# A change to a kernel

A Trainium2 kernel in raw Bass. Each change is traced through the code before it is run; then its result is given, and at the end why.

## The inputs

From the reference program:

~~~python
kernel_name = 'mk_conv_preact_d4_conv_nhwc384_d2d9ba'
~~~

The reference program's inputs, by name, type and shape:

~~~text
x: float32 [8, 8, 11, 384]
L0_conv_knowledge_mask: complex64 [8, 11, 384, 384]
L0_conv_polarization: float32 [8]
L0_conv_gauss_mean: float32 [8]
L0_conv_gauss_std: float32 [8]
L1_conv_knowledge_mask: complex64 [8, 11, 384, 384]
L1_conv_polarization: float32 [8]
L1_conv_gauss_mean: float32 [8]
L1_conv_gauss_std: float32 [8]
L2_conv_knowledge_mask: complex64 [8, 11, 384, 384]
L2_conv_polarization: float32 [8]
L2_conv_gauss_mean: float32 [8]
L2_conv_gauss_std: float32 [8]
L3_conv_knowledge_mask: complex64 [8, 11, 384, 384]
L3_conv_polarization: float32 [8]
L3_conv_gauss_mean: float32 [8]
L3_conv_gauss_std: float32 [8]
~~~

## The kernel

This version passes the check below. Parts that the changes do not touch are left out, as marked.

~~~python
import numpy as np
import concourse.bass as bass
import concourse.mybir as mybir
from contextlib import ExitStack
F32 = mybir.dt.float32
ALU = mybir.AluOpType
ACT = mybir.ActivationFunctionType
AX = mybir.AxisListType
B, N, C, S = 8, 8, 11, 384
LAYERS = 4
P = 128
BI = B * N
HALF = S // 2 + 1
REST = HALF - P
SCH = S // P
# ... lines 16 to 22 stand in the diff
TINY = 1e-17
GN_EPS = 1e-5
TWO_PI_HI = 6.28125
TWO_PI_LO = 2 * np.pi - 6.28125
ROUND = 12582912.0
COLS = {}
_at = 0
for _name, _n in (("ident", P), ("fold", P), ("samebatch", P), ("rows2", P), ("groupmean", BI),
                  ("pick16", 2 * B), ("spread8", P), ("onehot", N), ("rb", 2 * B), ("ones16", 2 * B)):
    COLS[_name] = (_at, _n)
    _at += _n
NCONST = _at
def constants():
# ... lines 36 to 39 left out
    ri, b, i = np.meshgrid(np.arange(2), np.arange(B), np.arange(N), indexing="ij")
    ri, b, i = ri.ravel(), b.ravel(), i.ravel()
    rb = np.repeat(np.arange(2), B), np.tile(np.arange(B), 2)
    put("ident", np.eye(P))
    put("fold", np.block([[np.eye(BI), -np.eye(BI)], [-np.eye(BI), np.eye(BI)]]))
    put("samebatch", (b[:BI, None] == b[None, :]) * 1.0)
    put("rows2", np.tile(np.eye(BI), (1, 2)))
    put("groupmean", (b[:BI, None] == b[None, :BI]) / (N * C * GE))
# ... lines 48 to 50 left out
    put("rb", np.eye(2 * B))
    put("ones16", np.ones((1, 2 * B)))
    s = np.arange(S)
    ang = 2 * np.pi * ((s[:, None] * s[None, :]) % S) / S
    dft = np.stack([np.cos(ang), -np.sin(ang)], 1).reshape(SCH, P, 2, S).transpose(1, 0, 2, 3)
    w = np.where((s == 0) | (s == S // 2), 1.0, 2.0)[:, None, None] / (S * N)
    inv = np.stack([np.cos(ang), -np.sin(ang)], 1) * w
    idft = np.zeros((P, 2, 2, S))
    idft[:, 0] = inv[:P]
    idft[P - REST:, 1] = inv[P:HALF]
    f = np.float32
    return (t.astype(f), np.ascontiguousarray(dft.reshape(P, -1)).astype(f),
            np.ascontiguousarray(idft.reshape(P, -1)).astype(f))
def smear_layers(nc, x, masks, pols, means, stds, const_d, dft_d, idft_d, out):
    ctx = ExitStack()
    with ctx:
        def sb(name, *shape):
            return ctx.enter_context(nc.sbuf_tensor(name, list(shape), F32))
        def ps(name, *shape):
            return ctx.enter_context(nc.psum_tensor(name, list(shape), F32))
        def sem(name):
            return ctx.enter_context(nc.semaphore(name))
        raw = sb("raw", P, RAW, SCH, 2 * S)
        squares = sb("squares", P, SCH, 2 * S)
        qsum = sb("qsum", P, SCH, S)
        wT = sb("wT", P, 4, SCH, S)
        expT = sb("expT", P, 2, SCH, S)
        kmax = sb("kmax", P, 4, SCH)
        negk = sb("negk", P, 4, SCH)
        zsum = sb("zsum", P, 4, SCH)
# ... lines 81 to 87 stand in the diff
        acc = sb("acc", P, 2, HALF)
        tmrow = sb("tmrow", 2 * B, N, HALF)
# ... lines 90 to 115 stand in the diff
        tiny2 = sb("tiny2", P, 1)
        gneps = sb("gneps", P, 1)
        pcol0 = sb("pcol0", N, 3, LAYERS)
        prow0 = sb("prow0", 1, 3, LAYERS, N)
        pcol = sb("pcol", P, 5, LAYERS)
        prow = sb("prow", 2 * B, 5, LAYERS, N)
        ptmp = sb("ptmp", P, 2, LAYERS * N)
        lcol = sb("lcol", P, 3)
        lrow = sb("lrow", 2 * B, 3, N)
        QT = ps("QT", P, SCH, 512)
        PA = ps("PA", P, 1024)
        PB = ps("PB", P, 1024)
        X = ps("X", P, 512)
        def con(name, rows):
            a, n = COLS[name]
            return cst[0:rows, a:a + n]
        ident = con("ident", P)
        SM = X[:, 0:HALF]
        TM = X[0:2 * B, SLOT:SLOT + HALF]
        raw_loaded = [sem(f"raw_loaded{k}") for k in range(RAW)]
        consts_loaded = sem("consts_loaded")
# ... lines 137 to 146 left out
        szT_ready = sem("szT_ready")
        szb_ready = sem("szb_ready")
        szrow_ready = sem("szrow_ready")
# ... lines 150 to 152 left out
        Et_ready = sem("Et_ready")
        smtm_ready = sem("smtm_ready")
        prod_ready = sem("prod_ready")
        tmrow_ready = sem("tmrow_ready")
        acc_done = sem("acc_done")
        Et_re_ready = sem("Et_re_ready")
# ... lines 159 to 168 left out
        centred_sq = sem("centred_sq")
        vtot_ready = sem("vtot_ready")
        var_psum = sem("var_psum")
        rstd_ready = sem("rstd_ready")
        dchot_ready = sem("dchot_ready")
        nb_psum = sem("nb_psum")
        corr_ready = sem("corr_ready")
        mix_exp = sem("mix_exp")
        mix_ready = sem("mix_ready")
        xn_ready = sem("xn_ready")
        xT_psum = sem("xT_psum")
        xT_ready = sem("xT_ready")
# ... lines 181 to 186 stand in the diff
        Yt_ready = sem("Yt_ready")
        y_psum = sem("y_psum")
        x_kept = sem("x_kept")
        pool_gate = sem("pool_gate")
        dve_gate = sem("dve_gate")
        x_final = sem("x_final")
        stored = sem("stored")
        class Tally:
            def __init__(self, per_layer, per_c):
                self.per_layer, self.per_c, self.n, self.base = per_layer, per_c, 0, 0
            def layer(self, l):
                if isinstance(self.base, int):
                    self.start = self.base + self.n
                self.base, self.n = l * (self.per_layer + C * self.per_c) + self.start, 0
            def channel(self, c):
                assert self.n == self.per_layer, (self.n, self.per_layer)
                self.base, self.n = self.base + self.per_layer + c * self.per_c, 0
            def end(self):
                assert self.n == self.per_c, (self.n, self.per_c)
# ... lines 206 to 212 stand in the diff
            return n + 1
        def wait(eng, s, value):
            if not isinstance(value, int) or value > 0:
                eng.wait_ge(s, value)
        def prologue(step):
            for g in range(-AHEAD, 0):
                step(0, g)
        block = ctx.enter_context(nc.Block())
        @block.sync
        def _(eng):
            def load(l, n, j, t):
                eng.dma_start(raw[:, j % RAW, :, :],
                              masks[l][j, n].rearrange("(m p) f -> p m f", p=P)).then_inc(raw_loaded[j % RAW], 16)
            for s in from_one:
# ... lines 227 to 233 stand in the diff
                for l in range(LAYERS):
                    eng.dma_start(pcol0[:, k, l:l + 1], par[l].rearrange("(i o) -> i o", o=1)).then_inc(consts_loaded, 16)
                    eng.dma_start(prow0[:, k, l, :], par[l].rearrange("(o i) -> o i", o=1)).then_inc(consts_loaded, 16)
            eng.dma_start(dft[:, :, :, :].rearrange("p a b s -> p (a b s)"), dft_d).then_inc(consts_loaded, 16)
            eng.dma_start(idft[:, :, :, :].rearrange("p a b s -> p (a b s)"), idft_d).then_inc(consts_loaded, 16)
            for j in range(4, RAW):
                load(0, 0, j, j)
            for l in range(LAYERS):
                with eng.Fori(1 if l == 0 else 0, C) as n:
                    it = n + l * C
                    for j in range(N):
                        eng.wait_ge(Et_ready, past((it - 1) * N + j + 1))
                        load(l, n, j, 0)
# ... lines 247 to 254 stand in the diff
        N_CONST_LOADS = 4 + 2 * 3 * LAYERS
        @block.scalar
        def _(eng):
            eng.preload_act_table_set("natural_log_exp_and_others")
            eng.wait_ge(consts_loaded, 16 * N_CONST_LOADS)
            eng.wait_ge(memset_done, 1)
            eng.wait_ge(trig_in, 1)
            eng.activation(pcol[:, 3:5, :], ptmp[:, 0:2, 0:LAYERS], ACT.Sin).then_inc(trig_out, 1)
            eng.wait_ge(trig_in, 2)
            eng.activation(prow[:, 3:5, :, :].rearrange("p a l i -> p a (l i)"), ptmp[0:2 * B, :, :],
                           ACT.Sin).then_inc(trig_out, 1)
            eng.preload_act_table_set("natural_log_exp_and_others")
            def take_squares(t, j):
                eng.wait_ge(raw_loaded[j % RAW], (t - (j % RAW)) * 2 + 16)
                wait(eng, qsum_ready, t)
                eng.activation(squares[:, :, :], raw[:, j % RAW, :, :], ACT.Square).then_inc(squares_ready, 1)
            def inverse_magnitude(t, j):
                eng.wait_ge(qT_ready, t + 1)
                wait(eng, Et_ready, past(t - 3))
                w = wT[:, j % 4, :, :]
                eng.activation(w, QT[:, :, 0:S], ACT.Ln, bias=tiny2[:, 0:1]).then_inc(ln_done, 1)
                eng.wait_ge(ln_done, t + 1)
                eng.activation(w, w, ACT.Exp, scale=-0.5).then_inc(rinv_ready, 1)
            def exponentials(t, j):
                eng.wait_ge(negk_ready, t + 1)
                for k in range(SCH):
# ... lines 281 to 305 stand in the diff
            prologue(step)
            with eng.Fori(0, LAYERS) as l:
                eng.wait_ge(mean_psum, l + 1)
                eng.activation(mean[:, :], PA[0:BI, 0:G], ACT.Copy).then_inc(mean_ready, 1)
# ... lines 310 to 316 stand in the diff
                eng.activation(rstd[:, :], rstd[:, :], ACT.Exp, scale=-0.5).then_inc(rstd_ready, 1)
                eng.wait_ge(corr_ready, l + 1)
                eng.activation(mixcol[:, :, :], mixcol[:, :, :], ACT.Square).then_inc(act_done, 1)
                eng.activation(mixrow[:, :, :, :], mixrow[:, :, :, :], ACT.Square).then_inc(act_done, 1)
# ... lines 321 to 335 stand in the diff
            def sum_squares(t):
                eng.wait_ge(squares_ready, t + 1)
                wait(eng, qT_ready, t)
                v = squares[:, :, :].rearrange("p m (t r) -> p m t r", r=2)
                eng.tensor_tensor(qsum[:, :, :], v[:, :, :, 0], v[:, :, :, 1], ALU.add).then_inc(qsum_ready, 1)
            def weights(t, j):
# ... lines 342 to 383 stand in the diff
                k = in_.shape[0]
                return eng.transpose(out, in_, cst[0:k, 0:k])
            eng.wait_ge(consts_loaded, 16 * N_CONST_LOADS)
            eng.matmul(PA[:, 0:3 * LAYERS], con("spread8", N), pcol0[:, :, :], start=True, stop=True)
            eng.matmul(PA[0:2 * B, 64:64 + 3 * LAYERS * N], con("ones16", 1), prow0[:, :, :, :],
                       start=True, stop=True).then_inc(params_ready, 1)
            def rows_of_sz(t):
                eng.wait_ge(szT_ready, t + 1)
                eng.wait_ge(Et_re_ready, t + 1)
                for u in range(2):
                    for k, n in ((0, P), (1, REST)):
                        last = turn(PA[:, u * HALF + k * P:u * HALF + k * P + n], szx[0:n, k, (1 - u) * BI:(3 - u) * BI])
                last.then_inc(szb_ready, 1)
            def transpose_squares(t):
                eng.wait_ge(qsum_ready, t + 1)
                wait(eng, kmax_done, t)
                for k in range(SCH):
                    for m in range(SCH):
                        last = turn(QT[:, k, m * P:(m + 1) * P], qsum[:, m, k * P:(k + 1) * P])
                last.then_inc(qT_ready, 1)
            def transpose_weights(t, j):
                eng.wait_ge(w_ready, t + 1)
                wait(eng, Et_ready, past(t))
                for m in range(SCH):
                    for k, n in ((0, P), (1, REST)):
                        last = turn(PB[:, m * SLOT + k * P:m * SLOT + k * P + n], wT[0:n, j % 4, k, m * P:(m + 1) * P])
                last.then_inc(wN_ready, 1)
            def transpose_raw(t, j, ri):
                if ri == 0:
                    wait(eng, szrow_ready, t)
                else:
                    eng.wait_ge(En_ready, t + 1)
                bank = (PA, PB)[ri]
                v = raw[:, j % RAW, :, :].rearrange("p m (t r) -> p m t r", r=2)
                for k in range(SCH):
                    for m, n in ((0, P), (1, REST)):
                        last = turn(bank[:, k * SLOT + m * P:k * SLOT + m * P + n], v[0:n, m, k * P:(k + 1) * P, ri])
                last.then_inc(rT_ready, 1)
            def products_sm(t, j):
                eng.wait_ge(En_ready, t + 1)
                wait(eng, prod_ready, past(t))
                wait(eng, tmrow_ready, past(t))
                for m in range(SCH):
                    for ri in range(2):
                        eng.matmul(SM, sig[:, m, (1 - ri) * BI:(3 - ri) * BI], En[:, j % 2, ri, m, :],
                                   start=(m == 0 and ri == 0), stop=(m == SCH - 1 and ri == 1))
            def products_tm(t, j):
# ... lines 431 to 447 stand in the diff
                if j + 1 >= 0:
# ... lines 449 to 459 stand in the diff
                    for ri in range(2):
                        for k in range(SCH):
# ... lines 462 to 473 stand in the diff
                eng.matmul(PB[0:BI, 0:G], con("groupmean", P), gtot[:, :], start=True, stop=True).then_inc(var_psum, 1)
                eng.wait_ge(dchot_ready, l + 1)
                eng.matmul(PA[:, 0:C * N], con("samebatch", BI), dchot[:, :, :], start=True, stop=True)
# ... lines 477 to 531 stand in the diff
                                                  (PA[0:2 * B, 64:64 + 3 * LAYERS * N],
                                                   prow[:, 0:3, :, :], 2 * B, LAYERS * N))):
                v = dst.rearrange("p a l -> p (a l)") if k == 0 else dst.rearrange("p a l i -> p (a l i)")
                ins = eng.tensor_copy(v, src)
                then(ins)
                pol, std = v[:, 0:w], v[:, 2 * w:3 * w]
                r, turns = ptmp[0:n, 0, 0:w], ptmp[0:n, 1, 0:w]
                then(eng.reciprocal(std, std))
                then(eng.tensor_scalar(turns, pol, 1 / (2 * np.pi), ROUND, ALU.mult, ALU.add))
                then(eng.tensor_scalar(turns, turns, ROUND, None, ALU.subtract))
                then(eng.scalar_tensor_tensor(r, turns, -TWO_PI_HI, pol, ALU.mult, ALU.add))
                then(eng.scalar_tensor_tensor(r, turns, -TWO_PI_LO, r, ALU.mult, ALU.add))
                then(eng.tensor_scalar(r, r, 3.1415925, -3.1415925, ALU.min, ALU.max))
                then(eng.tensor_scalar(turns, r, -1.0, None, ALU.mult))
                then(eng.tensor_tensor(turns, turns, r, ALU.max))
                then(eng.tensor_scalar(turns, turns, -1.0, np.pi / 2, ALU.mult, ALU.add))
                eng.tensor_scalar(turns, turns, 1.0, None, ALU.mult).then_inc(trig_in, 1)
                eng.wait_ge(trig_out, k + 1)
            eng.tensor_copy(zinv[:, 0:1], tiny2[:, :]).then_inc(params_read, 1)
            def magnitudes(t, j):
                eng.wait_ge(rinv_ready, t + 1)
                wait(eng, w_ready, t - 1)
                eng.sem_inc(dve_gate, 1)
                for k in range(SCH):
                    last = eng.tensor_tensor_reduce(expT[:, j % 2, k, :], QT[:, k, 0:S], wT[:, j % 4, k, :], 1.0, 0.0,
                                                    ALU.mult, ALU.max, kmax[:, j % 4, k:k + 1])
                last.then_inc(kmax_done, 1)
                eng.wait_ge(kmax_done, t + 1)
# ... lines 560 to 570 stand in the diff
                eng.wait_ge(wN_ready, t + 1)
                wait(eng, smtm_ready, past(t - 1))
                v = raw[:, j % RAW, :, :].rearrange("p m (t r) -> p m t r", r=2)
                eng.scalar_tensor_tensor(En[:, j % 2, 0, :, :], v[:, :, 0:HALF, 0], TINY, view(PB), ALU.add, ALU.mult)
                eng.tensor_tensor(En[:, j % 2, 1, :, :], v[:, :, 0:HALF, 1], view(PB), ALU.mult).then_inc(En_ready, 1)
            def mask_transposed(t, j, ri):
                eng.wait_ge(rT_ready, 2 * t + ri + 1)
                w = wT[:, j % 4, :, 0:HALF]
                if ri == 0:
                    eng.scalar_tensor_tensor(Et[:, j % 2, 0, :, :], view(PA), TINY, w, ALU.add, ALU.mult).then_inc(Et_re_ready, 1)
                else:
                    eng.tensor_tensor(Et[:, j % 2, 1, :, :], view(PB), w, ALU.mult).then_inc(Et_ready, 1)
            def products(t, j):
                eng.wait_ge(smtm_ready, past(t + 1))
                eng.wait_ge(szrow_ready, t + 1)
                wait(eng, acc_done, past(t))
# ... lines 587 to 596 stand in the diff
                if j + 3 >= 0:
# ... lines 598 to 627 stand in the diff
                    eng.wait_ge(centred_sq, PIECES * l + k + 1)
                    then(eng.tensor_reduce(vpart[:, k, :], v.rearrange("p c g e -> p g c e"), AX.XY, ALU.add))
                eng.tensor_reduce(gtot[0:BI, :], vpart[:, :, :].rearrange("p k g -> p g k"), AX.X, ALU.add).then_inc(vtot_ready, 1)
                eng.wait_ge(rstd_ready, l + 1)
                then(eng.scalar_tensor_tensor(gtmp[:, :, :], mean[:, :].unsqueeze(1).to_broadcast([BI, C, G]), -float(GE),
                                              gsum[:, :, :], ALU.mult, ALU.add))
                then(eng.tensor_tensor(gtmp[:, :, :], gtmp[:, :, :], rstd[:, :].unsqueeze(1).to_broadcast([BI, C, G]), ALU.mult))
                then(eng.tensor_reduce(dc[:, :], gtmp[:, :, :], AX.X, ALU.add))
                eng.tensor_tensor(dchot[:, :, :], dc[:, :].unsqueeze(2).to_broadcast([BI, C, N]),
                                  con("onehot", BI).unsqueeze(1).to_broadcast([BI, C, N]), ALU.mult).then_inc(dchot_ready, 1)
# ... lines 638 to 640 left out
                then(eng.tensor_copy(lrow[:, 2:3, :], prow[:, 3:4, l, :]))
                eng.wait_ge(nb_psum, l + 1)
                eng.tensor_copy(nb[:, :, :].rearrange("p c n -> p (c n)"), PA[:, 0:C * N])
                eng.tensor_copy(xi[:, :], PA[:, 96:96 + C])
                then(eng.tensor_copy(nb16[:, :, :].rearrange("p c n -> p (c n)"), PA[0:2 * B, 128:128 + C * N]))
                then(eng.tensor_tensor(mixcol[:, :, :], nb[:, :, :], xi[:, :].unsqueeze(2).to_broadcast([P, C, N]), ALU.mult))
                then(eng.tensor_scalar(mixcol[:, :, :], mixcol[:, :, :], 1.0 / S, lcol[:, 0:1], ALU.mult, ALU.subtract))
                eng.tensor_scalar(mixcol[:, :, :], mixcol[:, :, :], lcol[:, 1:2], None, ALU.mult)
                wait(eng, mixB_ready, past(l * C))
                then(eng.tensor_tensor(mixrow[:, :, :, :], nb16[:, :, :].unsqueeze(3).to_broadcast([2 * B, C, N, N]),
                                       nb16[:, :, :].unsqueeze(2).to_broadcast([2 * B, C, N, N]), ALU.mult))
                mr = mixrow[:, :, :, :].rearrange("p c j i -> p (c j) i")
                def row(k):
                    return lrow[:, k, :].unsqueeze(1).to_broadcast([2 * B, C * N, N])
                then(eng.scalar_tensor_tensor(mr, mr, 1.0 / S, row(0), ALU.mult, ALU.subtract))
                eng.tensor_tensor(mr, mr, row(1), ALU.mult).then_inc(corr_ready, 1)
                eng.wait_ge(act_done, 4 * l + 4)
                eng.wait_ge(mix_exp, l + 1)
                then(eng.tensor_reduce(keep[:, 0:C], mixcol[0:BI, :, :], AX.X, ALU.add))
                eng.tensor_scalar(keep[:, 0:C], keep[:, 0:C], -1.0 / N, 1.0, ALU.mult, ALU.add)
                eng.tensor_scalar(mixcol[:, :, :], mixcol[:, :, :], lcol[:, 2:3], None, ALU.mult)
                eng.tensor_tensor(mr, mr, row(2), ALU.mult).then_inc(mix_ready, 1)
                eng.wait_ge(mix_ready, l + 1)
                fetch(l * (C + 1), 0)
# ... lines 665 to 693 stand in the diff
    from concourse.bass_utils import run_bass_kernel_spmd as _run
    nc = _bacc.Bacc("TRN2", target_bir_lowering=False, num_devices=1)
    arrays = {}
    def give(name, a):
        arrays[name] = np.ascontiguousarray(a)
        return nc.dram_tensor(name, arrays[name].shape, F32, kind="ExternalInput").ap()
    x = give("x", inputs["x"])
    par = {k: [] for k in _PARAMS}
    for l in range(LAYERS):
# ... lines 703 to 708 left out
    out = nc.dram_tensor("out", (B, N, C, S), F32, kind="ExternalOutput").ap()
# ... lines 710 to 712 left out
~~~

## The check

Each version is built for the chip and then run in the instruction-level simulator with its race detector on. The run must end, and the outputs must be finite and agree with the reference within bounds. A version can fail by a data race, a semaphore race, a deadlock, NaN or inf, wrong values, a read of memory that it has not written, or a refusal by the build. The simulator fills memory that was never written with NaN and refuses most reads of bytes that still belong to an earlier tile.

## Change 1, to the kernel above

~~~diff
--- before.py
+++ after.py
@@ -16,7 +16,7 @@
 G, GE = 32, S // 32
 TILES = N * C * LAYERS
 RAW = 8
-PIECE = 3
+PIECE = 2
 PIECES = -(-C // PIECE)
 AHEAD = 4
 SLOT = 256
@@ -81,7 +81,7 @@
         zinv = sb("zinv", P, SCH)
         En = sb("En", P, 2, 2, SCH, HALF)
         Et = sb("Et", P, 2, 2, SCH, HALF)
-        szT = sb("szT", P, SCH, 3 * B)
+        szT = sb("szT", P, 2, SCH, 3 * B)
         szx = sb("szx", P, 2, 3 * BI)
         szrow = sb("szrow", P, 2, HALF)
         prod = sb("prod", P, 2, HALF)
@@ -90,26 +90,27 @@
         mixB = sb("mixB", 2 * B, N, P)
         mixrow = sb("mixrow", 2 * B, C, N, N)
         sig = sb("sig", P, SCH + 1, 3 * BI)
+        sigY = sb("sigY", P, 2, 3 * BI)
         signext = sb("signext", P, SCH + 1, 3 * BI)
         xT = sb("xT", P, SCH, BI)
-        xall = sb("xall", BI, C + 1, S)
+        xall = sb("xall", BI, C + 2, S)
         xn = sb("xn", P, S)
-        scr = sb("scr", BI, PIECE, S)
+        scr = sb("scr", P, PIECE, S)
         gsum = sb("gsum", BI, C, G)
-        gtmp = sb("gtmp", BI, C, G)
+        gtmp = scr[0:BI, 0, 0:C * G].rearrange("p (c g) -> p c g", g=G)
         gtot = sb("gtot", P, G)
         vpart = sb("vpart", BI, PIECES, G)
         mean = sb("mean", BI, G)
         rstd = sb("rstd", BI, G)
         dc = sb("dc", BI, C)
         dchot = sb("dchot", BI, C, N)
-        nb = sb("nb", P, C, N)
+        nb = scr[:, 1, 0:C * N].rearrange("p (c n) -> p c n", n=N)
         xi = sb("xi", P, C)
         nb16 = sb("nb16", 2 * B, C, N)
         mixcol = sb("mixcol", P, C, N)
         keep = sb("keep", BI, C + 1)
         Yt = sb("Yt", P, 2, P)
-        Ytmp = sb("Ytmp", P, 2, P)
+        Ytmp = scr[:, 0, 0:2 * P].rearrange("p (k q) -> p k q", k=2)
         cst = sb("cst", P, NCONST)
         dft = sb("dft", P, SCH, 2, S)
         idft = sb("idft", P, 2, 2, S)
@@ -181,6 +182,8 @@
         sig_psum = sem("sig_psum")
         signext_ready = sem("signext_ready")
         sig_ready = sem("sig_ready")
+        sigY_ready = sem("sigY_ready")
+        y_steps = sem("y_steps")
         mixB_ready = sem("mixB_ready")
         t1_psum = sem("t1_psum")
         ya_psum = sem("ya_psum")
@@ -206,7 +209,7 @@
             def next(self):
                 self.n += 1
                 return self.base + (self.n - 1)
-        from_one = (Et_ready, prod_ready, sig_psum, sig_ready, ya_psum, tmrow_ready,
+        from_one = (x_kept, szb_ready, y_psum, Et_ready, prod_ready, sig_psum, sig_ready, ya_psum, tmrow_ready,
                     smtm_ready, acc_done, xT_psum, mixB_ready, Yt_ready, t1_psum,
                     x_final)
         def past(n):
@@ -227,7 +230,7 @@
                 eng.sem_inc(s, 1)
             load(0, 0, 0, 0)
             eng.dma_start(cst[:, :], const_d).then_inc(consts_loaded, 16)
-            eng.dma_start(xall[:, 0:C, :], x.rearrange("b i c s -> (b i) c s")).then_inc(consts_loaded, 16)
+            eng.dma_start(xall[:, 1:C + 1, :], x.rearrange("b i c s -> (b i) c s")).then_inc(consts_loaded, 16)
             for j in range(1, 4):
                 load(0, 0, j, j)
             for k, par in enumerate((pols, means, stds)):
@@ -247,8 +250,8 @@
             for j in range(AHEAD):
                 eng.wait_ge(Et_ready, past(TILES - N + j + 1))
                 load(0, 0, j, 0)
-            eng.wait_ge(x_final, past(C * LAYERS))
-            eng.dma_start(out.rearrange("b i c s -> (b i) c s"), xall[:, 0:C, :]).then_inc(stored, 16)
+            eng.wait_ge(x_final, past((C + 1) * LAYERS))
+            eng.dma_start(out.rearrange("b i c s -> (b i) c s"), xall[:, 1:C + 1, :]).then_inc(stored, 16)
             eng.wait_ge(stored, 16)
             for j in range(AHEAD):
                 eng.wait_ge(raw_loaded[j], 16 * (TILES // RAW + 1))
@@ -281,25 +284,33 @@
                     a = expT[:, j % 2, k, :]
                     e = eng.activation(a, a, ACT.Exp, bias=negk[:, j % 4, k:k + 1], accum_out=zsum[:, j % 4, k:k + 1])
                 e.then_inc(exp_ready, 1)
+            def rows_of_sz(t, j, c):
+                eng.wait_ge(szb_ready, past(t + 1))
+                eng.wait_ge(prod_ready, past(t))
+                eng.activation(szrow[:, :, :], PA[:, 0:2 * HALF], ACT.Copy,
+                               scale=mixcol[:, c, j:j + 1]).then_inc(szrow_ready, 1)
             def step(base, j, c=None):
                 t = base + j
-                if c is not None:
-                    eng.wait_ge(szb_ready, t + 1)
-                    wait(eng, prod_ready, past(t))
-                    eng.activation(szrow[:, :, :], PA[:, 0:2 * HALF], ACT.Copy,
-                                   scale=mixcol[:, c, j:j + 1]).then_inc(szrow_ready, 1)
                 if j + 4 >= 0:
                     take_squares(t + 4, j + 4)
+                if c is not None:
+                    if j == 4:
+                        fetch_x(c[1])
+                    if j == 5:
+                        fetch_sig(c[1], c[2])
+                    rows_of_sz(t, j, c[0])
                 if j + 3 >= 0:
                     inverse_magnitude(t + 3, j + 3)
                 if j + 2 >= 0:
                     exponentials(t + 2, j + 2)
-            def fetch(f, copies):
+            def fetch_x(f):
                 eng.wait_ge(xT_psum, past(f + 1))
-                wait(eng, sig_psum, past(f))
-                eng.activation(xT[:, :, :], PA[:, 0:S].rearrange("p (k r) -> p k r", r=P)[:, :, 0:BI], ACT.Copy).then_inc(xT_ready, 1)
+                eng.wait_ge(sig_psum, past(f))
+                eng.activation(xT[:, :, :], PA[:, 0:S].rearrange("p (k r) -> p k r", r=P)[:, :, 0:BI],
+                               ACT.Copy).then_inc(xT_ready, 1)
+            def fetch_sig(f, copies):
                 eng.wait_ge(sig_psum, past(f + 1))
-                wait(eng, sig_ready, past(copies))
+                eng.wait_ge(sig_ready, past(copies))
                 view = PB[:, 0:(SCH + 1) * 2 * BI].rearrange("p (a b) -> p a b", a=SCH + 1)
                 eng.activation(signext[:, :, BI:3 * BI], view, ACT.Copy)
                 eng.activation(signext[:, :, 0:BI], view[:, :, BI:2 * BI], ACT.Copy, scale=-1.0).then_inc(signext_ready, 1)
@@ -310,7 +321,7 @@
                 for k in range(PIECES):
                     n = min(PIECE, C - PIECE * k)
                     eng.wait_ge(centred, PIECES * l + k + 1)
-                    eng.activation(scr[:, 0:n, :], scr[:, 0:n, :], ACT.Square).then_inc(centred_sq, 1)
+                    eng.activation(scr[0:BI, 0:n, :], scr[0:BI, 0:n, :], ACT.Square).then_inc(centred_sq, 1)
                 eng.wait_ge(var_psum, l + 1)
                 eng.activation(rstd[:, :], PB[0:BI, 0:G], ACT.Ln, bias=gneps[0:BI, 0:1]).then_inc(act_done, 1)
                 eng.wait_ge(act_done, 4 * l + 1)
@@ -321,15 +332,14 @@
                 eng.wait_ge(act_done, 4 * l + 3)
                 eng.activation(mixcol[:, :, :], mixcol[:, :, :], ACT.Exp, scale=-0.5).then_inc(act_done, 1)
                 eng.activation(mixrow[:, :, :, :], mixrow[:, :, :, :], ACT.Exp, scale=-0.5).then_inc(mix_exp, 1)
-                fetch(l * (C + 1), l * C)
+                fetch_x(l * (C + 1))
+                fetch_sig(l * (C + 1), l * C)
                 with eng.Fori(0, C) as c:
                     it = l * C + c
                     for j in range(N):
                         if j == 0:
                             eng.wait_ge(mix_ready, l + 1)
-                        step(it * N, j, c)
-                        if j == 3:
-                            fetch(it + l + 1, it + 1)
+                        step(it * N, j, (c, it + l + 1, it + 1))
         @block.gpsimd
         def _(eng):
             eng.wait_ge(consts_loaded, 16 * N_CONST_LOADS)
@@ -342,42 +352,39 @@
                 eng.wait_ge(exp_ready, t + 1)
                 w = wT[:, j % 4, :, :]
                 eng.tensor_tensor(w, w, expT[:, j % 2, :, :], ALU.mult).then_inc(w_ready, 1)
-            def sum_over_j(t, j, it):
+            def sum_over_j(t, j, f):
                 eng.wait_ge(prod_ready, past(t + 1))
                 if j == 0:
-                    wait(eng, ya_psum, past(it))
+                    eng.wait_ge(ya_psum, past(f + 1))
                     eng.sem_inc(pool_gate, 1)
                     eng.tensor_copy(acc[:, :, :], prod[:, :, :]).then_inc(acc_done, 1)
                 else:
                     eng.wait_ge(acc_done, past(t))
                     eng.tensor_tensor(acc[:, :, :], acc[:, :, :], prod[:, :, :], ALU.add).then_inc(acc_done, 1)
-            def step(base, j, it=None):
+            def step(base, j, f=None):
                 t = base + j
                 if j + 4 >= 0:
                     sum_squares(t + 4)
+                if f is not None and j > 0:
+                    sum_over_j(t - 1, j - 1, f)
                 if j + 2 >= 0:
                     weights(t + 2, j + 2)
-                if it is not None:
-                    sum_over_j(t, j, it)
             prologue(step)
             with eng.Fori(0, LAYERS) as l:
                 with eng.Fori(0, C) as c:
                     it = l * C + c
-                    eng.wait_ge(signext_ready, it + l + 1)
-                    eng.wait_ge(smtm_ready, past(it * N))
-                    eng.wait_ge(Yt_ready, past(it))
-                    eng.sem_inc(pool_gate, 1)
-                    eng.tensor_copy(sig[:, :, :], signext[:, :, :]).then_inc(sig_ready, 1)
+                    f = it + l
                     for j in range(N):
-                        if j == 1:
+                        if j == 2:
                             eng.wait_ge(mix_ready, l + 1)
-                            eng.wait_ge(t1_psum, past(it))
+                            eng.wait_ge(t1_psum, past(f + 1))
                             eng.tensor_tensor(
                                 mixB[:, :, :].rearrange("p j (r i) -> p j r i", i=N),
                                 con("rb", 2 * B).unsqueeze(1).unsqueeze(3).to_broadcast([2 * B, N, 2 * B, N]),
                                 mixrow[:, c, :, :].unsqueeze(2).to_broadcast([2 * B, N, 2 * B, N]),
                                 ALU.mult).then_inc(mixB_ready, 1)
-                        step(it * N, j, it)
+                        step(it * N, j, f)
+                    sum_over_j(it * N + N - 1, N - 1, f)
         @block.tensor
         def _(eng):
             def turn(out, in_):
@@ -431,17 +438,22 @@
                 eng.wait_ge(Et_ready, past(t + 1))
                 for k in range(SCH):
                     for ri in range(2):
-                        last = eng.matmul(TM, szT[:, k, (1 - ri) * B:(3 - ri) * B], Et[:, j % 2, ri, k, :],
+                        last = eng.matmul(TM, szT[:, j % 2, k, (1 - ri) * B:(3 - ri) * B], Et[:, j % 2, ri, k, :],
                                           start=(k == 0 and ri == 0), stop=(k == SCH - 1 and ri == 1))
                 last.then_inc(smtm_ready, 1)
-            def step(base, j, it=None):
+            def step(base, j, it=None, f=None):
                 t = base + j
-                if it is not None:
-                    rows_of_sz(t)
                 if j + 3 >= 0:
                     transpose_squares(t + 3)
+                if it is not None:
+                    between(t, j, it, f)
                 if j + 1 >= 0:
                     transpose_weights(t + 1, j + 1)
+                if it is not None:
+                    if j == 0:
+                        eng.wait_ge(sig_ready, past(it + 1))
+                    rows_of_sz(t)
+                if j + 1 >= 0:
                     transpose_raw(t + 1, j + 1, 0)
                 if it is not None:
                     products_sm(t, j)
@@ -449,11 +461,12 @@
                     transpose_raw(t + 1, j + 1, 1)
                 if it is not None:
                     products_tm(t, j)
-            def fetch(f):
+            def fetch_x(f):
                 eng.wait_ge(xn_ready, f + 1)
                 for k in range(SCH):
                     last = turn(PA[:, k * P:(k + 1) * P], xn[:, k * P:(k + 1) * P])
                 last.then_inc(xT_psum, 1)
+            def fetch_sig(f):
                 eng.wait_ge(xT_ready, f + 1)
                 for m in range(SCH + 1):
                     s0 = m * P if m < SCH else REST
@@ -462,12 +475,52 @@
                             last = eng.matmul(PB[:, (2 * m + ri) * BI:(2 * m + ri + 1) * BI], dft[:, k, ri, s0:s0 + P],
                                               xT[:, k, :], start=(k == 0), stop=(k == SCH - 1))
                 last.then_inc(sig_psum, 1)
+            def finish_smears(it):
+                eng.wait_ge(Et_re_ready, it * N + 1)
+                eng.wait_ge(mixB_ready, past(it))
+                eng.wait_ge(tmrow_ready, past(it * N))
+                for k, s0 in ((0, 0), (1, REST)):
+                    for j in range(N):
+                        last = eng.matmul(PA[:, k * P:(k + 1) * P], tmrow[:, j, s0:s0 + P], mixB[:, j, :],
+                                          start=(j == 0), stop=(j == N - 1))
+                last.then_inc(t1_psum, 1)
+                eng.wait_ge(acc_done, past(it * N))
+                eng.wait_ge(Et_ready, past(it * N + 1))
+                for k, s0 in ((0, 0), (1, REST)):
+                    for ri in range(2):
+                        a = k * P + ri * BI
+                        last = eng.matmul(PB[:, a:a + BI], acc[:, ri, s0:s0 + P], con("fold", P)[:, ri * BI:(ri + 1) * BI],
+                                          start=True, stop=True)
+                last.then_inc(ya_psum, 1)
+            def finish_y(f):
+                eng.wait_ge(Yt_ready, past(f + 1))
+                for k in range(2):
+                    for ri in range(2):
+                        last = eng.matmul(PA[0:BI, 0:S], Yt[:, k, ri * BI:(ri + 1) * BI], idft[:, k, ri, :],
+                                          start=(k == 0 and ri == 0), stop=(k == 1 and ri == 1))
+                last.then_inc(y_psum, 1)
+            def between(t, j, it, f):
+                if j == 0:
+                    eng.wait_ge(signext_ready, f + 1)
+                    finish_smears(it)
+                    eng.wait_ge(Yt_ready, past(f + 1))
+                if j == 2:
+                    eng.wait_ge(Et_re_ready, t + 1)
+                    finish_y(f)
+                    eng.wait_ge(x_final, past(f + 1))
+                if j == 4:
+                    eng.wait_ge(Et_re_ready, t + 1)
+                    fetch_x(f + 1)
+                if j == 5:
+                    eng.wait_ge(Et_ready, past(t + 1))
+                    fetch_sig(f + 1)
+                    eng.wait_ge(signext_ready, f + 2)
             eng.wait_ge(params_read, 1)
             prologue(step)
             with eng.Fori(0, LAYERS) as l:
                 eng.wait_ge(gtot_ready, l + 1)
                 eng.wait_ge(Et_re_ready, l * C * N + 1)
-                eng.wait_ge(x_final, past(l * C))
+                eng.wait_ge(x_final, past(l * (C + 1)))
                 eng.matmul(PA[0:BI, 0:G], con("groupmean", P), gtot[:, :], start=True, stop=True).then_inc(mean_psum, 1)
                 eng.wait_ge(vtot_ready, l + 1)
                 eng.wait_ge(Et_ready, past(l * C * N + 1))
@@ -477,55 +530,30 @@
                 eng.matmul(PA[:, 96:96 + C], con("rows2", BI), dc[:, :], start=True, stop=True)
                 eng.matmul(PA[0:2 * B, 128:128 + C * N], con("pick16", BI), dchot[:, :, :],
                            start=True, stop=True).then_inc(nb_psum, 1)
-                fetch(l * (C + 1))
+                fetch_x(l * (C + 1))
+                fetch_sig(l * (C + 1))
                 with eng.Fori(0, C) as c:
                     it = l * C + c
                     for j in range(N):
-                        if j == 0:
-                            eng.wait_ge(sig_ready, past(it + 1))
-                            eng.wait_ge(x_final, past(it))
-                        if j == 4:
-                            eng.wait_ge(signext_ready, it + l + 2)
-                        step(it * N, j, it)
-                        if j == 3:
-                            eng.wait_ge(Et_re_ready, it * N + j + 2)
-                            eng.wait_ge(Et_ready, past(it * N + j + 2))
-                            fetch(it + l + 1)
-                    eng.wait_ge(tmrow_ready, past((it + 1) * N))
-                    eng.wait_ge(mixB_ready, past(it + 1))
-                    eng.wait_ge(Et_re_ready, (it + 1) * N + 1)
-                    for k, s0 in ((0, 0), (1, REST)):
-                        for j in range(N):
-                            last = eng.matmul(PA[:, k * P:(k + 1) * P], tmrow[:, j, s0:s0 + P], mixB[:, j, :],
-                                              start=(j == 0), stop=(j == N - 1))
-                    last.then_inc(t1_psum, 1)
-                    eng.wait_ge(acc_done, past((it + 1) * N))
-                    eng.wait_ge(Et_ready, past((it + 1) * N + 1))
-                    for k, s0 in ((0, 0), (1, REST)):
-                        for ri in range(2):
-                            a = k * P + ri * BI
-                            last = eng.matmul(PB[:, a:a + BI], acc[:, ri, s0:s0 + P], con("fold", P)[:, ri * BI:(ri + 1) * BI],
-                                              start=True, stop=True)
-                    last.then_inc(ya_psum, 1)
-                    eng.wait_ge(Yt_ready, past(it + 1))
-                    for k in range(2):
-                        for ri in range(2):
-                            last = eng.matmul(PA[0:BI, 0:S], Yt[:, k, ri * BI:(ri + 1) * BI], idft[:, k, ri, :],
-                                              start=(k == 0 and ri == 0), stop=(k == 1 and ri == 1))
-                    last.then_inc(y_psum, 1)
+                        step(it * N, j, it, it + l)
+                finish_smears(l * C + C)
+                finish_y(l * (C + 1) + C)
         @block.vector
         def _(eng):
-            chain = Tally(per_layer=16, per_c=2 * N + 3)
+            chain = Tally(per_layer=18, per_c=2 * N + 1)
             def then(ins):
                 n = chain.next()
                 ins.then_inc(dve_done, 1)
                 eng.wait_ge(dve_done, n + 1)
             eng.memset(tiny2[:, :], TINY * TINY)
-            eng.memset(gneps[:, :], GN_EPS)
             eng.memset(keep[:, :], 0.0)
             eng.memset(xn[:, :], 0.0)
             eng.memset(gtot[:, :], 0.0)
-            eng.memset(xall[:, C, :], 0.0).then_inc(memset_done, 1)
+            eng.memset(xall[:, 0, :], 0.0)
+            eng.memset(xall[:, C + 1, :], 0.0)
+            for a in (acc, tmrow, mixB, sig):
+                eng.memset(a[:, :, :], 0.0)
+            eng.memset(gneps[:, :], GN_EPS).then_inc(memset_done, 1)
             eng.wait_ge(memset_done, 1)
             eng.wait_ge(params_ready, 1)
             for k, (src, dst, n, w) in enumerate(((PA[:, 0:3 * LAYERS], pcol[:, 0:3, :], P, LAYERS),
@@ -560,11 +588,12 @@
                 eng.tensor_scalar(negk[:, j % 4, :], kmax[:, j % 4, :], -1.0, None, ALU.mult).then_inc(negk_ready, 1)
             def scaled_signal(t, j):
                 eng.wait_ge(exp_ready, t + 1)
+                eng.wait_ge(szb_ready, past(t))
                 then(eng.reciprocal(zinv[:, :], zsum[:, j % 4, :]))
                 v = sig[:, 0:SCH, :].rearrange("p k (q i) -> p k q i", i=N)[:, :, :, j]
-                then(eng.tensor_tensor(szT[:, :, :], v, zinv[:, :].unsqueeze(2).to_broadcast([P, SCH, 3 * B]), ALU.mult))
+                then(eng.tensor_tensor(szT[:, j % 2, :, :], v, zinv[:, :].unsqueeze(2).to_broadcast([P, SCH, 3 * B]), ALU.mult))
                 eng.tensor_copy(szx[:, :, :].rearrange("p k (q i) -> p k q i", i=N),
-                                szT[:, 0:2, :].unsqueeze(3).to_broadcast([P, 2, 3 * B, N])).then_inc(szT_ready, 1)
+                                szT[:, j % 2, 0:2, :].unsqueeze(3).to_broadcast([P, 2, 3 * B, N])).then_inc(szT_ready, 1)
             def view(bank):
                 return bank[:, 0:SCH * SLOT].rearrange("p (k s) -> p k s", s=SLOT)[:, :, 0:HALF]
             def mask_natural(t, j):
@@ -587,10 +616,39 @@
                 eng.tensor_tensor(prod[:, :, :], szrow[:, :, :], SM.unsqueeze(1).to_broadcast([P, 2, HALF]),
                                   ALU.mult).then_inc(prod_ready, 1)
                 eng.tensor_copy(tmrow[:, j, :], TM).then_inc(tmrow_ready, 1)
-            def step(base, j, it=None):
+            def finish_smears(f):
+                eng.wait_ge(t1_psum, past(f + 1))
+                t1 = PA[:, 0:2 * P].rearrange("p (k q) -> p k q", k=2)
+                for ri in range(2):
+                    eng.tensor_tensor(Yt[:, :, ri * BI:(ri + 1) * BI], t1[:, :, ri * BI:(ri + 1) * BI],
+                                      sigY[:, :, BI:2 * BI], ALU.mult)
+                eng.tensor_tensor(Ytmp[:, :, 0:BI], t1[:, :, BI:2 * BI], sigY[:, :, 0:BI], ALU.mult)
+                eng.tensor_tensor(Ytmp[:, :, BI:2 * BI], t1[:, :, 0:BI], sigY[:, :, 2 * BI:3 * BI],
+                                  ALU.mult).then_inc(y_steps, 1)
+                eng.wait_ge(y_steps, 2 * f + 1)
+                eng.tensor_tensor(Yt[:, :, :], Yt[:, :, :], Ytmp[:, :, :], ALU.add).then_inc(y_steps, 1)
+                eng.wait_ge(y_steps, 2 * f + 2)
+                eng.wait_ge(ya_psum, past(f + 1))
+                eng.tensor_tensor(Yt[:, :, :], Yt[:, :, :], PB[:, 0:2 * P].rearrange("p (k q) -> p k q", k=2),
+                                  ALU.add).then_inc(Yt_ready, 1)
+            def finish_x(f, row):
+                eng.wait_ge(y_psum, past(f + 1))
+                eng.wait_ge(x_kept, past(f))
+                eng.tensor_tensor(xall[:, row, :], xall[:, row, :], PA[0:BI, 0:S], ALU.add).then_inc(x_final, 1)
+            def keep_signal(f):
+                eng.wait_ge(Yt_ready, past(f))
+                eng.sem_inc(dve_gate, 1)
+                eng.tensor_copy(sigY[:, :, :], sig[:, 0:SCH + 1:SCH, :]).then_inc(sigY_ready, 1)
+            def step(base, j, it=None, f=None, row=None):
                 t = base + j
                 if it is not None:
                     scaled_signal(t, j)
+                    if j > 0:
+                        products(t - 1, j - 1)
+                    if j == 0:
+                        finish_smears(f)
+                    if j == 2:
+                        finish_x(f, row)
                 if j + 1 >= 0:
                     mask_natural(t + 1, j + 1)
                     mask_transposed(t + 1, j + 1, 0)
@@ -598,30 +656,28 @@
                     magnitudes(t + 3, j + 3)
                 if j + 1 >= 0:
                     mask_transposed(t + 1, j + 1, 1)
-                if it is not None:
-                    products(t, j)
             def fetch(f, c):
                 wait(eng, xT_psum, past(f))
                 def gv(a):
                     return a.rearrange("p (g e) -> p g e", e=GE)
                 def gb(a):
                     return a.unsqueeze(2).to_broadcast([BI, G, GE])
-                then(eng.tensor_tensor(gv(xn[0:BI, :]), gv(xall[:, c, :]), gb(mean[:, :]), ALU.subtract))
+                then(eng.tensor_tensor(gv(xn[0:BI, :]), gv(xall[:, c + 1, :]), gb(mean[:, :]), ALU.subtract))
                 eng.tensor_tensor(gv(xn[0:BI, :]), gv(xn[0:BI, :]), gb(rstd[:, :]), ALU.mult).then_inc(xn_ready, 1)
                 eng.wait_ge(xn_ready, f + 1)
-                eng.scalar_tensor_tensor(xall[:, c, :], xn[0:BI, :], keep[:, :].unsqueeze(2)[:, c, :], xall[:, c, :],
+                eng.scalar_tensor_tensor(xall[:, c + 1, :], xn[0:BI, :], keep[:, :].unsqueeze(2)[:, c, :], xall[:, c + 1, :],
                                          ALU.mult, ALU.add).then_inc(x_kept, 1)
             eng.wait_ge(consts_loaded, 16 * N_CONST_LOADS)
             prologue(step)
             with eng.Fori(0, LAYERS) as l:
                 chain.layer(l)
-                xg = xall[:, 0:C, :].rearrange("p c (g e) -> p c g e", e=GE)
+                xg = xall[:, 1:C + 1, :].rearrange("p c (g e) -> p c g e", e=GE)
                 then(eng.tensor_reduce(gsum[:, :, :], xg, AX.X, ALU.add))
                 eng.tensor_reduce(gtot[0:BI, :], gsum[:, :, :].rearrange("p c g -> p g c"), AX.X, ALU.add).then_inc(gtot_ready, 1)
                 eng.wait_ge(mean_ready, l + 1)
                 for k in range(PIECES):
                     n = min(PIECE, C - PIECE * k)
-                    v = scr[:, 0:n, :].rearrange("p c (g e) -> p c g e", e=GE)
+                    v = scr[0:BI, 0:n, :].rearrange("p c (g e) -> p c g e", e=GE)
                     eng.tensor_tensor(v, xg[:, PIECE * k:PIECE * k + n, :, :],
                                       mean[:, :].unsqueeze(1).unsqueeze(3).to_broadcast([BI, n, G, GE]),
                                       ALU.subtract).then_inc(centred, 1)
@@ -665,29 +721,24 @@
                 with eng.Fori(0, C) as c:
                     it = l * C + c
                     chain.channel(c)
+                    f = it + l
+                    keep_signal(f)
+                    eng.wait_ge(sigY_ready, f + 1)
+                    eng.wait_ge(signext_ready, f + 1)
+                    eng.tensor_copy(sig[:, :, :], signext[:, :, :]).then_inc(sig_ready, 1)
+                    eng.wait_ge(sig_ready, past(it + 1))
                     for j in range(N):
-                        if j == 0:
-                            eng.wait_ge(sig_ready, past(it + 1))
-                        step(it * N, j, it)
+                        step(it * N, j, it, f, c)
                         if j == 3:
-                            fetch(it + l + 1, c + 1)
-                    s = sig[:, 0:SCH + 1:SCH, :]
-                    t1 = PA[:, 0:2 * P].rearrange("p (k q) -> p k q", k=2)
-                    eng.wait_ge(t1_psum, past(it + 1))
-                    for ri in range(2):
-                        eng.tensor_tensor(Yt[:, :, ri * BI:(ri + 1) * BI], t1[:, :, ri * BI:(ri + 1) * BI],
-                                          s[:, :, BI:2 * BI], ALU.mult)
-                    eng.tensor_tensor(Ytmp[:, :, 0:BI], t1[:, :, BI:2 * BI], s[:, :, 0:BI], ALU.mult)
-                    then(eng.tensor_tensor(Ytmp[:, :, BI:2 * BI], t1[:, :, 0:BI], s[:, :, 2 * BI:3 * BI], ALU.mult))
-                    then(eng.tensor_tensor(Yt[:, :, :], Yt[:, :, :], Ytmp[:, :, :], ALU.add))
-                    eng.wait_ge(ya_psum, past(it + 1))
-                    eng.tensor_tensor(Yt[:, :, :], Yt[:, :, :], PB[:, 0:2 * P].rearrange("p (k q) -> p k q", k=2),
-                                      ALU.add).then_inc(Yt_ready, 1)
-                    eng.wait_ge(y_psum, it + 1)
-                    eng.wait_ge(x_kept, it + l + 1)
-                    eng.tensor_tensor(xall[:, c, :], xall[:, c, :], PA[0:BI, 0:S], ALU.add).then_inc(x_final, 1)
-                    eng.wait_ge(x_final, past(it + 1))
+                            fetch(f + 1, c + 1)
+                    products(it * N + N - 1, N - 1)
                     chain.end()
+                f = l * (C + 1) + C
+                keep_signal(f)
+                eng.wait_ge(sigY_ready, f + 1)
+                finish_smears(f)
+                finish_x(f, C)
+                eng.wait_ge(x_final, past(f + 1))
 _PARAMS = ("knowledge_mask", "polarization", "gauss_mean", "gauss_std")
 def kernel(**inputs):
     import concourse.bacc as _bacc
~~~

### Trace

1. Hunks in order.
- `PIECE` 3 to 2, so `PIECES` goes 4 to 6.
- `szT` gains a parity dimension.
- `sigY` is new. `xall` gets a row in front. `gtmp`, `nb` and `Ytmp` become views of `scr`, now on P partitions.
- New semaphores `sigY_ready` and `y_steps`; `x_kept`, `szb_ready` and `y_psum` join `from_one`.
- Sync: loads and stores `xall[:, 1:C + 1]`; the last wait is on `x_final` at `past((C + 1) * LAYERS)`.
- Scalar: `rows_of_sz` moves behind `take_squares`; `fetch` splits into `fetch_x` (j 4) and `fetch_sig` (j 5).
- Gpsimd: `sum_over_j` lags one tile, the `sig` copy leaves, and `mixB` moves to j 2.
- Tensor: the end-of-channel work moves into `between` of the next channel, on PA and PB; `rows_of_sz` moves behind `transpose_weights`.
- Vector: memsets for `acc`, `tmrow`, `mixB` and `sig`; `finish_smears`, `finish_x`, `keep_signal`; `products` lags one tile; Tally constants change.

2. Space and shapes. Added per partition: `sigY` 1536 B, `szT` 288, `xall` 1536. Removed: `scr` 1536, `gtmp` 1408, `nb` 352, `Ytmp` 1024. The net is 960 B less. `gtmp` needs 11*32 = 352 of 384 columns, `nb` 88, `Ytmp` 256. All fit.

3. Tally. Six pieces instead of four add two `then` calls per layer, so 16 to 18. Per channel, `scaled_signal` has two for each of 8 tiles and `fetch` has one, which gives 17 = 2*N + 1. Both asserts hold.

4. Offset semaphores. `szb_ready` is waited with `past` in Scalar `rows_of_sz` and in `scaled_signal`, `y_psum` in `finish_x`, and `x_kept` as `past(f)`. For f = l*12 + c the row finished is c, which is channel c-1, kept by fetch f-1, so f increments are right. At c = 0 it is dummy row 0, zeroed by memset and never stored. Total `x_final` increments are 12 per layer, matching the sync wait.

5. First trip, f = 0: are `finish_smears` inputs written? `tmrow`, `mixB`, `acc` and `sig` are zeroed before `memset_done`, and Tensor starts after `params_read`, which Vector increments later. `sigY` is copied from zero `sig`. The products are finite zeros.

6. `sig` overwritten by Vector at channel start: Tensor readers of the old `sig` finished, since `products(it*N + 7)` waited for `smtm_ready` at `past(t + 1)`. `keep_signal` is closed by `sigY_ready` at f+1. `signext` is guarded by `sig_ready` at `past(copies)`.

7. `mixB` at j 2 waits `t1_psum` at `past(f + 1)`, and `acc` at tile 0 waits `ya_psum` at `past(f + 1)`. Both name the `finish_smears` of this f, which counts the extra call per layer. The write-after-read on each is closed.

8. Now the PSUM lending in `between`, place by place. PA and PB are lent to another engine each time, so each return needs a wait before Tensor writes the bank again.
- j 0: t1 goes to PA and ya to PB. Vector reads both, and `eng.wait_ge(Yt_ready, past(f + 1))` follows. Closed.
- j 2: `finish_y` writes PA; `x_final` at `past(f + 1)` follows. Closed.
- j 5: `fetch_sig` writes PB; `signext_ready` at f+2 follows. Closed.
- j 4: `fetch_x(f + 1)` writes `PA[:, 0:S]` and increments `xT_psum`. No wait follows. The wait on `xT_ready` stands only in `fetch_sig`, one step later.

9. What does Tensor do after `fetch_x` at j 4, with t = 4 of the first channel and f = 0? `transpose_weights(5, 5)` writes PB. Then `rows_of_sz(4)` transposes into `PA[:, u*HALF + ...]`, columns 0 to 385, all over the 384 columns Scalar has to copy to `xT`. Its waits are `szT_ready` >= 5 and `Et_re_ready` >= 5.

10. Could either wait, or those of `transpose_weights`, imply the Scalar copy is complete?
- `szT_ready` 5 comes from Vector `scaled_signal(4)`: `exp_ready` 5 (Scalar step 2) and `szb_ready` at `past(4)` (tile 3's rows). Neither includes the copy.
- `Et_re_ready` 5 comes from Vector step 3.
- `w_ready` 6 comes from Gpsimd `weights(5)` in step 3, fed by `exp_ready` 6 from Scalar step 3.
- `Et_ready` at `past(5)` is met in Vector step 3.

Scalar's copy sits in its step 4, after `take_squares(8)`, and its completion goes into `xT_ready`. No condition in front of `rows_of_sz(4)` depends on it.

11. Does program order help? The matmuls run in order among themselves, but Scalar is a separate engine. The Trainium skill's PSUM page says the chip neither stalls nor arbitrates when Tensor writes a bank another engine reads in the same quadrant. So Tensor's PA write and Scalar's PA read are unordered; a late Scalar would also copy sz rows in place of the spectrum input. In the old code `fetch` held the `xT_ready` wait directly behind the transposes, before any other PA write. The head of the layer still calls `fetch_x` and `fetch_sig` together and is safe.

12. Is a deadlock met earlier? Vector at j 0: `scaled_signal`, then `finish_smears` waits t1, which Tensor issues in `between` before `transpose_weights`, needing only `tmrow` and `acc` of the previous channel, both completed at its end. `products(t - 1)` waits `smtm_ready` of Tensor step t-1; Tensor `products_sm(t)` waits `prod_ready` at `past(t)`, given in Vector step t behind `szb_ready` at `past(t)`. Scalar j 4 waits `xT_psum`, which needs `xn_ready` from Vector's j 3. No cycle appears. `magnitudes(t + 3)` waits `w_ready` t+2 from Gpsimd step t-1, also free.

13. Aliases of `scr`: Scalar squares use it only in the layer head, with `centred` and `centred_sq` handing it over. `Ytmp` is written by Vector after `t1_psum`, and its read is covered by `y_steps` and `Yt_ready`. `gtmp` and `nb` are read on Vector with `then` calls between. Nothing further is found here.

14. Weighing: the build asserts hold, the counts match and the waits progress. The unordered pair on PA at j 4 occurs in every channel and rests on fully printed functions. The forecast is that the race detector reports Tensor's `rows_of_sz` write against Scalar's `xT` read of PA; wrong values would be only a later consequence.

Verdict before the run: it fails with a data race (chance of passing: 6 in 100).

### Result

The version failed with a data race.

~~~text
PsumBankConflict: PSUM bank conflict (core 0): PE WRITE(PA) and the earlier Activation READ(PA) both use PSUM bank 3, partitions 0-31, and nothing orders them: the earlier instruction is Activation instruction #64 and engine PE is only synchronized with Activation instructions through #62.
Prior Instruction I-657 : ACT Activation wait:S[sig_psum]>=R[Activation_tmp_654] out=[dt.float32@xT_set:[[192, 128], [1, 192]]] in=[dt.float32@PA_set:[[1024, 128], [128, 3], [1, 64]], 0, 1, 0] func=ActivationFunctionType.Copy  update:S[xT_ready]++1
Current Instruction I-1329 :  PE Matmult wait:S[Et_re_ready]>=R[PE_tmp_1123] out=[dt.float32@PA_set:[[1024, 128], [1, 128]]] in=[dt.float32@cst_set:[[760, 128], [1, 128]], dt.float32@szx_set+64:[[384, 128], [1, 128]]] start_tensor_calc=True stop_tensor_calc=True is_transpose=True tile_size=(128, 128) tile_position=(0, 0) 
~~~

## Trying a fix

Steps 8 to 11 found this fault. I-657 is the Scalar copy of PA into `xT`, #64. I-1329 is the first `turn` of `rows_of_sz`, from `szx` at offset 64, behind `Et_re_ready`. Tensor is ordered only through #62, so `between` must wait for `xT_ready` at j 4.

~~~diff
--- before.py
+++ after.py
@@ -512,4 +512,5 @@
                     eng.wait_ge(Et_re_ready, t + 1)
                     fetch_x(f + 1)
+                    eng.wait_ge(xT_ready, f + 2)
                 if j == 5:
                     eng.wait_ge(Et_ready, past(t + 1))
~~~

Call f + 1 of `fetch_x` is number f + 2, so count f + 2 of `xT_ready` marks its copy complete before Tensor writes PA again. Scalar reaches that copy after `take_squares(t + 4)`, which needs Tensor only through `transpose_squares(t + 2)`, so no cycle appears. The next increment needs a later `xT_psum`, so the count is safe. The other loans of PA and PB look closed; a fault hidden behind this one is the remaining risk. Chance of passing: 80 in 100.

The patched version passed the check.

The run confirms the cause and, in the simulator only as nothing was run on a chip, the cure. It gives up one overlap: at j 4 `transpose_weights(t + 1)`, which writes PB, now also waits for the copy. "needs Tensor only through" leaves out that Scalar first passes `rows_of_sz(t - 1)`, whose `szb_ready` comes later in Tensor's step t - 1, though still before `fetch_x`. No other place needs mending.

## Why change 1 failed

The deciding rule: a PE write needs an order after another engine's read of the same PSUM bank and quadrant. It comes from the message and from the Trainium skill's PSUM page. Before the change, the wait inside `fetch` gave that order. The page says an overlap raises `PSUM_COLLISION` and that colliding reads mostly get wrong data, so the result on a chip could be wrong; that was not run.

The trace in hindsight. The forecast was right, and steps 8, 10 and 11 hold, as does step 9 but for one clause. Step 2 is false in "The net is 960 B less": it omits `vpart`, which grows from 4 to 6 pieces of 32 floats, 256 B, so the net is 704 B less. The fit still holds. Step 1 is false in "the last wait is on `x_final`": Sync waits for `stored` and `raw_loaded` after it. Step 5 is false in "Tensor starts after `params_read`": its two parameter matmuls come before that wait, but they read none of the four zeroed tensors. Step 9 is false in "the 384 columns Scalar has to copy": the view ends in `[:, :, 0:BI]`, so it copies 192 of them; the overlap remains. Step 12 is false in "needing only `tmrow` and `acc`": that work also waits for `signext_ready`, `Et_re_ready`, `mixB_ready` and `Et_ready`; the passing run shows no deadlock from them. The patched version, with only this wait added, settles for the simulator the doubts on counts, deadlock and the `scr` views in steps 3 to 7, 12 and 13. The trace named no second fault, and none showed.

To carry over. When a paired hand-over such as `fetch` is split across pipeline steps, check whether the producer's wait that opened the second half also protected the PSUM bank from its own next write. Every write to that bank, in a quadrant that the reader uses, that now stands between the halves must be ordered after the reader's completion, by a wait of its own or by one that already implies it.
